# A change to a kernel

A Trainium2 kernel in Tile. Each change is traced through the code before it is run; then its result is given, and at the end why.

## The inputs

The reference program's inputs, by name, type and shape:

~~~text
L0_attn_x: float32 [4, 512, 256]
L0_attn_W_K: float32 [16, 128, 256]
L0_attn_W_Q: float32 [16, 128, 256]
L0_attn_W_V: float32 [16, 128, 256]
L0_attn_W_O: float32 [256, 2048]
L0_ffn_down_w: float32 [256, 128]
L0_ffn_down_b: float32 [128]
L0_ffn_up_w: float32 [128, 256]
L0_ffn_up_b: float32 [256]
L0_ffn_router_w: float32 [256, 8]
L0_ffn_router_b: float32 [8]
L0_ffn_shared_w1: float32 [128, 128]
L0_ffn_shared_b1: float32 [128]
L0_ffn_shared_w2: float32 [128, 128]
L0_ffn_shared_b2: float32 [128]
L0_ffn_core_w: float32 [256, 256]
L0_ffn_core_b: float32 [256]
L0_ffn_e0_w1: float32 [128, 128]
L0_ffn_e0_b1: float32 [128]
L0_ffn_e0_w2: float32 [128, 128]
L0_ffn_e0_b2: float32 [128]
L0_ffn_e1_w1: float32 [128, 256]
L0_ffn_e1_b1: float32 [256]
L0_ffn_e1_w2: float32 [256, 128]
L0_ffn_e1_b2: float32 [128]
L0_ffn_e2_w1: float32 [128, 384]
L0_ffn_e2_b1: float32 [384]
L0_ffn_e2_w2: float32 [384, 128]
L0_ffn_e2_b2: float32 [128]
L0_ffn_e3_w1: float32 [128, 512]
L0_ffn_e3_b1: float32 [512]
L0_ffn_e3_w2: float32 [512, 128]
L0_ffn_e3_b2: float32 [128]
L0_ffn_e4_w1: float32 [128, 128]
L0_ffn_e4_b1: float32 [128]
L0_ffn_e4_w2: float32 [128, 128]
L0_ffn_e4_b2: float32 [128]
L0_ffn_e5_w1: float32 [128, 256]
L0_ffn_e5_b1: float32 [256]
L0_ffn_e5_w2: float32 [256, 128]
L0_ffn_e5_b2: float32 [128]
L0_ffn_e6_w1: float32 [128, 384]
L0_ffn_e6_b1: float32 [384]
L0_ffn_e6_w2: float32 [384, 128]
L0_ffn_e6_b2: float32 [128]
L0_ffn_e7_w1: float32 [128, 512]
L0_ffn_e7_b1: float32 [512]
L0_ffn_e7_w2: float32 [512, 128]
L0_ffn_e7_b2: float32 [128]
L0_c: float32 [4, 256]
L0_wmod: float32 [256, 1536]
~~~

## The kernel

This version passes the check below. Parts that the changes do not touch are left out, as marked.

~~~python
from contextlib import ExitStack
import numpy as np
import concourse.bass as bass
import concourse.tile as tile
from concourse import mybir
from concourse.bass import ts
from concourse.masks import make_causal_mask, make_identity
# ... lines 8 to 13 stand in the diff
PSUM = bass.MemoryType.PSUM
P = 128
B, S, D = 4, 512, 256
H, DH = 16, 128
NT = S // P
DC = D // P
HG = 4
NG = H // HG
L = 128
HID = (128, 256, 384, 512, 128, 256, 384, 512)
E = len(HID)
# ... lines 25 to 30 stand in the diff
U_W1, U_W2, U_LAST, U_CORE, U_DOWN = 0, 5, 10, 11, 12
UP_AT = 2 * P
C_B1, C_B2, C_DOWN = 0, NCH + 1, NCH + 1 + E + 1
C_END = C_DOWN + 1
R_UP, R_CORE, R_ROUTER, R_COST, R_DESC = 0, D, 2 * D, 2 * D + E, 2 * D + 2 * E
R_END = R_DESC + E
E_AT = (256, 0, 384, 768)
E_STEP = 384
E_END = 1280
R = 32
NB = P // R
PAIR_AT = (0, 4, 7, 9)
PAIRS = 10
# ... lines 44 to 49 stand in the diff
    tc: tile.TileContext,
    x: bass.AP,
    wqk: bass.AP,
    wv: bass.AP,
    wo: bass.AP,
    wf: bass.AP,
    router: bass.AP,
    cols: bass.AP,
    rows: bass.AP,
    c_t: bass.AP,
    wmod: bass.AP,
    out: bass.AP,
):
    nc = tc.nc
    const = ctx.enter_context(tc.tile_pool(name="const", bufs=1))
    work = ctx.enter_context(tc.tile_pool(name="work", bufs=2))
    small = ctx.enter_context(tc.tile_pool(name="small", bufs=2))
    psum = ctx.enter_context(tc.tile_pool(name="psum", bufs=2, space=PSUM))
    dram = ctx.enter_context(tc.tile_pool(name="dram", bufs=1, space=bass.MemoryType.DRAM))
    def mm3(o, w, m, start: bool, stop: bool):
        (wh, wl), (mh, ml) = w, m
        nc.tensor.matmul(o, lhsT=wl, rhs=mh, start=start, stop=False)
        nc.tensor.matmul(o, lhsT=wh, rhs=ml, start=False, stop=False)
        nc.tensor.matmul(o, lhsT=wh, rhs=mh, start=False, stop=stop)
    def f32(a: bass.AP) -> bass.AP:
# ... lines 75 to 88 stand in the diff
    def load_x(b: int):
# ... lines 90 to 96 stand in the diff
        nc.sync.dma_start(st, src)
        if tag == "wu":
            u = const.tile([P, 2, 512], F32R, tag=tag, name=nm, bufs=10)
        else:
            u = work.tile([P, 2, 512], F32R, tag=tag, name=nm)
# ... lines 102 to 135 stand in the diff
    nc.vector.memset(mask[:, : NT - 1, :], 0.0)
    make_causal_mask(nc, mask[:, NT - 1, :], mask_val=MASKED)
    maskf = mask.rearrange("p t k -> p (t k)")
    def spread(k: int, n: int) -> bass.AP:
        return ident[:n, k : k + 1].to_broadcast([n, P])
    sc_e = small.tile([P, DC, B], F32, tag="silu_e", name="sc_e")
    nc.scalar.activation(sc_e, cT, AF.Exp, scale=-1.0)
    sc_d = small.tile([P, DC, B], F32, tag="silu_d", name="sc_d")
    nc.vector.tensor_scalar(sc_d, sc_e, 1.0, None, ALU.add)
    sc_r = small.tile([P, DC, B], F32, tag="silu_r", name="sc_r")
# ... lines 146 to 187 stand in the diff
            pg, lhsT=spread(b, B), rhs=gates[:, which, :], start=True, stop=True
        )
        t = const.tile([P, D], F32, tag=f"gate{b}", name=f"gate_{b}_{which}")
        nc.scalar.copy(t, pg)
        return t
    def normed(b: int, which: int):
        st = small.tile([P, NT, 6], F32, tag="st", name=f"st_{b}_{which}")
        mv = small.tile([P, NT, 2], F32, tag="mv", name=f"mv_{b}_{which}")
        for t in range(NT):
            nc.vector.bn_stats(st[:, t, :], xs[b][:, t, :])
# ... lines 198 to 212 stand in the diff
                xn[:, :, t, :],
                xs[b][:, t, :].rearrange("p (c d) -> p c d", c=DC),
                mv[:, t, 0:1],
                rstd[:, t : t + 1],
                ALU.subtract,
                ALU.mult,
            )
        return xn
    def modulated(b: int, which: int, xn):
        hF = xn.rearrange("p c t d -> p c (t d)")
        hi = const.tile([P, DC, S], F32R, tag=f"hTh{b}", name=f"hTh_{b}_{which}")
        lo = const.tile([P, DC, S], F32R, tag=f"hTl{b}", name=f"hTl_{b}_{which}")
        for c in range(DC):
# ... lines 226 to 297 stand in the diff
        tot = small.tile([P, NT], F32, tag="tot", name=f"tot_{b}_{h}", bufs=4)
        inv = small.tile([P, NT], F32, tag="inv", name=f"inv_{b}_{h}", bufs=4)
        for t in range(NT):
            n = (t + 1) * P
            ps = psum.tile([P, S], F32, tag="sc", name=f"ps_{b}_{h}_{t}")
            if t == 0:
                nc.tensor.matmul(ps[:, :n], lhsT=q[0], rhs=k[0], start=True, stop=True)
            else:
                at = ts(t - 1, P)
                mm3(ps[:, :n], (q[1][:, at], q[2][:, at]), (k[1][:, :n], k[2][:, :n]), True, True)
            et = e[:, E_AT[t] : E_AT[t] + n]
            nc.vector.tensor_tensor_reduce(
                out=et,
                in0=ps[:, :n],
                in1=maskf[:, S - n :],
                scale=-SCALE,
                scalar=BIG,
                op0=ALU.add,
                op1=ALU.min,
                accum_out=nm[:, t : t + 1],
            )
# ... lines 319 to 329 stand in the diff
        to = tb.rearrange("p i (n r) -> p n i r", r=R)
        nc.vector.transpose(to[:, 0], blocks[:, E_AT[0] // P])
        for c in range(NT):
            t = max(c, 1)
            n = NT - t
            first = PAIR_AT[c] + t - c
            at, step = E_AT[t] // P + c, E_STEP // P
            nc.vector.transpose(
                to[:, first : first + n], blocks[:, at : at + (n - 1) * step + 1 : step]
            )
        moved = dram.tile([NB, R, NB, X], F32, tag="moved", name=f"moved_{b}_{h}")
# ... lines 341 to 344 left out
        aT = work.tile([P, NB, X], F32, tag="aT", name=f"aT_{b}_{h}", bufs=3)
        nc.sync.dma_start(aT, moved.rearrange("i s a x -> (i s) a x"))
        return aT
    def parted(b: int, h: int, aT):
        hi = work.tile([P, NB, X_LAST], F32R, tag="aTh", name=f"aTh_{b}_{h}")
        full = aT[:, :, :X_LAST]
        nc.scalar.copy(hi, full)
        lo = full.bitcast(F32R)
        rest(nc.gpsimd, lo, full, hi)
        return hi, lo, aT[:, :, X_LAST:]
    def mixed(b: int, h: int, aT):
        hi, lo, last = aT
        vh, vl, vf = vs[b, h // 2]
        d = ts(h % 2, DH)
        pz = psum.tile([P, NB, NT, R], F32, tag="av", name=f"pz_{b}_{h}", bufs=1)
        for c in range(NT - 1):
            s = slice(PAIR_AT[c] * R, PAIR_AT[c + 1] * R)
            mm3(pz[:, :, c:, :], (vh[:, c, d], vl[:, c, d]), (hi[:, :, s], lo[:, :, s]), c == 0, False)
        nc.tensor.matmul(pz[:, :, NT - 1, :], lhsT=vf[:, d], rhs=last, start=False, stop=True)
        zh = work.tile([P, S], F32R, tag="zh", name=f"zh_{b}_{h}", bufs=3)
        zl = work.tile([P, S], F32R, tag="zl", name=f"zl_{b}_{h}", bufs=3)
        by_block = "p (t a r) -> p a t r"
        nc.scalar.copy(zh.rearrange(by_block, a=NB, r=R), pz)
        rest(
            nc.vector,
            zl.rearrange(by_block, a=NB, r=R),
            pz,
            zh.rearrange(by_block, a=NB, r=R),
        )
        return zh, zl
    def pair(a: bass.AP) -> bass.AP:
        return a.unsqueeze(1).to_broadcast([P, 2, a.shape[-1]])
    outs: dict[tuple[int, int], list] = {}
    def project_out(b: int, h: int, z):
        g, j = h // HG, h % HG
        if j == 0:
            outs[b, g] = [
                psum.tile([P, 2, D], F32, tag=f"po{u}", name=f"po_{b}_{g}_{u}", bufs=1)
                for u in range(NT // 2)
            ]
        for u, po in enumerate(outs[b, g]):
            for t in range(2):
                tok = ts(2 * u + t, P)
                mm3(
                    po[:, t, :],
                    (z[0][:, tok], z[1][:, tok]),
                    part(wo_u[h // 2], (h % 2) * D, D),
                    j == 0 and t == 0,
                    j == HG - 1 and t == 1,
                )
            if j == HG - 1:
                tmp = work.tile([P, 2, D], F32, tag="tmp", name=f"tmp_{b}_{g}_{u}")
                nc.vector.tensor_tensor(tmp, po, pair(gate_a[b]), ALU.mult)
                xu = xs[b][:, 2 * u : 2 * u + 2, :]
                nc.gpsimd.tensor_tensor(xu, xu, tmp, ALU.add)
    def each(a: bass.AP) -> bass.AP:
# ... lines 401 to 423 stand in the diff
        nc.scalar.activation(lg, lg, AF.Exp)
        nc.vector.tensor_reduce(sm, lg, AX.X, ALU.add)
        nc.vector.reciprocal(sm, sm)
        nc.vector.tensor_tensor(lg, lg, each(sm), ALU.mult)
        def top(nm):
            m, s, first, hot = t2("m" + nm), t3("s" + nm), t2("f" + nm), t3("h" + nm)
            nc.vector.tensor_reduce(m, lg, AX.X, ALU.max)
            nc.vector.tensor_tensor(s, lg, each(m), ALU.is_equal)
            nc.vector.tensor_tensor(s, s, row(R_DESC), ALU.mult)
            nc.vector.tensor_reduce(first, s, AX.X, ALU.max)
            nc.vector.tensor_tensor(hot, s, each(first), ALU.is_equal)
# ... lines 435 to 440 left out
        nc.scalar.activation(g2, g2, AF.Exp)
        nc.vector.tensor_scalar(g1, g2, 1.0, None, ALU.add)
        nc.vector.reciprocal(g1, g1)
        nc.vector.tensor_mul(g2, g2, g1)
        nc.vector.tensor_tensor(hot1, hot1, each(g1), ALU.mult)
        nc.vector.tensor_tensor(hot2, hot2, each(g2), ALU.mult)
        nc.vector.tensor_tensor(hot1, hot1, hot2, ALU.add)
        gt = small.tile([P, NT, 2, E], F32, tag="r_gt", name=f"r_gt_{b}", bufs=B)
        hi = gt[:, :, 0, :].bitcast(F32R)
        nc.vector.tensor_copy(hi, hot1)
        rest(nc.vector, gt[:, :, 1, :], hot1, hi)
        return gt
# ... lines 453 to 462 stand in the diff
    ]
# ... lines 464 to 492 stand in the diff
            else:
                start_batch(b + 1)
        if b == 0 and h < HG:
            if h + 2 < HG:
                wqk_u[h + 2] = load_unit(wqk[h + 2], f"wqk{h + 2}")
            if h == 0:
# ... lines 499 to 506 stand in the diff
        waiting.append((b, h, turned(b, h, e)))
        if b == B - 1 and h + HG < H:
            wqk_u[h + HG] = load_unit(wqk[h + HG], f"wqk{h + HG}")
            if h % 2 == 0:
                wv_u[(h + HG) // 2] = load_unit(wv[(h + HG) // 2], f"wv{(h + HG) // 2}")
        if b == 0 and h >= HG and h % 2 == 0:
# ... lines 513 to 534 stand in the diff
        )
    def w2(i: int):
# ... lines 537 to 626 stand in the diff
                    rhs=gT,
                    start=True,
                    stop=True,
                )
                spreads[e] = work.tile([P, S], F32, tag="tmp", name=f"spread_{b}_{e}")
# ... lines 632 to 684 stand in the diff
    a = {k.removeprefix("L0_"): np.asarray(v) for k, v in inputs.items()}
    def chunked(w):
        return w.reshape(-1, P, w.shape[1]).transpose(1, 0, 2).reshape(P, -1)
    def heads(w):
        return w.reshape(H, DH, DC, P).transpose(0, 3, 2, 1)
    q, k, v = (heads(a[f"attn_W_{n}"]) for n in "QKV")
    firsts = [a[f"ffn_e{e}_w1"] for e in range(E)] + [a["ffn_shared_w1"]]
    seconds = [a[f"ffn_e{e}_w2"] for e in range(E)] + [a["ffn_shared_w2"]]
    b1s = [a[f"ffn_e{e}_b1"] for e in range(E)] + [a["ffn_shared_b1"]]
    b2s = [a[f"ffn_e{e}_b2"] for e in range(E)] + [a["ffn_shared_b2"]]
    w1 = np.concatenate(firsts, axis=1)
    w2 = np.concatenate([chunked(w) for w in seconds], axis=1)
# ... lines 697 to 734 left out
    arrays, args = {}, []
    for name, v in packed.items():
        v = np.ascontiguousarray(v)
        arrays[f"in_{name}"] = v
        args.append(
            nc.dram_tensor(
# ... lines 741 to 748 left out
~~~

## The check

Each version is built for the chip and then run in the instruction-level simulator with its race detector on. The run must end, and the outputs must be finite and agree with the reference within bounds. A version can fail by a data race, a semaphore race, a deadlock, NaN or inf, wrong values, a read of memory that it has not written, or a refusal by the build. The simulator fills memory that was never written with NaN and refuses most reads of bytes that still belong to an earlier tile. Tile gives a tile its slot at its first write; tiles of one tag take their slots in the order in which the code first writes them, while other ready work may be reordered; a deadlock over slots is found when the kernel is built.

## Change 1, to the kernel above

~~~diff
--- before.py
+++ after.py
@@ -8,6 +8,7 @@
 from concourse._compat import with_exitstack
 F32 = mybir.dt.float32
 F32R = mybir.dt.float32r
+I32 = mybir.dt.int32
 AF = mybir.ActivationFunctionType
 ALU = mybir.AluOpType
 AX = mybir.AxisListType
@@ -25,6 +26,7 @@
 NCH = sum(HID) // P
 COST_LAMBDA = 1e-07
 LN_EPS = 1e-05
+RSQRT_BITS = float(0x5F3759DF)
 SCALE = 1.0 / DH**0.5
 MASKED = -1e10
 BIG = 3e38
@@ -44,6 +46,14 @@
 X = PAIRS * R
 X_LAST = PAIR_AT[NT - 1] * R
 LAG = 3
+LATE_UNITS = (
+    (3, "wu", 0),
+    (9, "e", 1),
+    (U_LAST, "e", 1),
+    (U_CORE, "T", 2),
+    (8, "wu", 4),
+    (4, "wu", 4),
+)
 @with_exitstack
 def adaln_attention_moe_kernel(
     ctx: ExitStack,
@@ -75,14 +85,9 @@
         return a.bitcast(F32)
     def rest(eng, lo, full, hi):
         eng.tensor_tensor(lo, full, f32(hi), ALU.subtract)
+    ctx.enter_context(tc.manual_schedule(engines={mybir.EngineType.PE}))
     cT = const.tile([P, DC, B], F32, tag="cT", name="cT")
     nc.sync.dma_start(cT, c_t.rearrange("(c p) b -> p c b", p=P))
-    wm = {}
-    for n in range(3):
-        for c in range(DC):
-            tag = ("zh", "zl")[c]
-            wm[n, c] = work.tile([P, 512], F32, tag=tag, name=f"wmod_{n}_{c}", bufs=3)
-            nc.sync.dma_start(wm[n, c], wmod[ts(c, P), ts(n, 512)])
     xs = []
     for b in range(B):
         xs.append(const.tile([P, NT, D], F32, tag=f"x{b}", name=f"x{b}"))
@@ -90,7 +95,13 @@
         nc.sync.dma_start(
             xs[b], x[b * S : (b + 1) * S, :].rearrange("(t p) d -> p t d", p=P)
         )
-    def load_unit(src: bass.AP, nm: str, early: bool = False, tag: str = "wu"):
+    wm = {}
+    def load_wm(n: int):
+        for c in range(DC):
+            tag = ("zh", "zl")[c]
+            wm[n, c] = work.tile([P, 512], F32, tag=tag, name=f"wmod_{n}_{c}", bufs=3)
+            nc.sync.dma_start(wm[n, c], wmod[ts(c, P), ts(n, 512)])
+    def load_unit(src: bass.AP, nm: str, early: bool = False, tag: str = "wu", seen=None):
         st = work.tile([P, 512], F32, tag="stage", name=f"st_{nm}")
         n = src.shape[-1]
         st = st[:, :n]
@@ -102,34 +113,65 @@
         hi, lo = u[:, 0, :n], u[:, 1, :n]
         if early:
             nc.scalar.copy(hi, st)
-            rest(nc.vector, lo, st, hi)
         else:
             nc.gpsimd.tensor_scalar(hi, st, 1.0, 1.0, ALU.mult, ALU.mult)
-            rest(nc.gpsimd, lo, st, hi)
+        rest(nc.gpsimd, lo, st, hi)
+        if seen:
+            seen(st)
         return hi, lo
     def part(u, at: int, n: int):
         return u[0][:, at : at + n], u[1][:, at : at + n]
+    later: dict[int, list] = {}
     wqk_u: dict[int, tuple] = {}
     wv_u: dict[int, tuple] = {}
     wo_u: dict[int, tuple] = {}
     wf_u: dict[int, tuple] = {}
-    def load_wf(u: int, tag: str = "wu"):
+    gb1 = const.tile([P, NCH], F32, tag="gb1", name="gb1")
+    cpart = const.tile([P, NCH], F32, tag="cpart", name="cpart")
+    def constant_part(u: int, st: bass.AP):
+        i = (u - U_W2) * 4
+        pc = psum.tile([P, 4], F32, tag="pj", name=f"pc_{u}", bufs=3)
+        for k in range(4):
+            nc.tensor.matmul(
+                pc[:, k : k + 1],
+                lhsT=st[:, ts(k, P)],
+                rhs=gb1[:, i + k : i + k + 1],
+                start=True,
+                stop=True,
+            )
+        nc.vector.tensor_copy(cpart[:, i : i + 4], pc)
+    def load_wf(u: int, tag: str = "wu", at: int | None = None):
+        def constant(st):
+            if at is None:
+                constant_part(u, st)
+            else:
+                later.setdefault(at, []).append((constant_part, u, st))
         wf_u[u] = load_unit(
-            wf[:, u * 512 : min((u + 1) * 512, wf.shape[1])], f"wf{u}", tag=tag
+            wf[:, u * 512 : min((u + 1) * 512, wf.shape[1])],
+            f"wf{u}",
+            tag=tag,
+            seen=constant if U_W2 <= u < U_LAST else None,
         )
+    ct = const.tile([P, C_END], F32, tag="cols", name="cols")
+    nc.gpsimd.dma_start(ct, cols)
+    b1 = ct[:, C_B1:C_B2]
+    nc.scalar.activation(gb1, b1[:, :NCH], AF.Gelu)
     load_x(0)
+    load_wm(0)
     wv_u[0] = load_unit(wv[0], "wv0", True)
     wqk_u[0] = load_unit(wqk[0], "wqk0", True)
+    load_wm(1)
+    load_wm(2)
     wqk_u[1] = load_unit(wqk[1], "wqk1", True)
     for b in range(1, B):
         load_x(b)
-    ct = const.tile([P, C_END], F32, tag="cols", name="cols")
-    nc.gpsimd.dma_start(ct, cols)
     rt = const.tile([P, R_END], F32, tag="rows", name="rows")
     nc.gpsimd.dma_start(rt, rows.partition_broadcast(P))
     router_w = const.tile([P, DC, E], F32, tag="router", name="router")
     nc.gpsimd.dma_start(router_w, router.rearrange("p (c n) -> p c n", n=E))
-    b1 = ct[:, C_B1:C_B2]
+    rw = const.tile([P, DC, 2, E], F32R, tag="rw", name="rw")
+    nc.vector.tensor_copy(rw[:, :, 0, :], router_w)
+    rest(nc.vector, rw[:, :, 1, :], router_w, rw[:, :, 0, :])
     ident = const.tile([P, P], F32, tag="ident", name="ident")
     make_identity(nc, ident)
     mask = const.tile([P, NT, P], F32, tag="mask", name="mask")
@@ -146,42 +188,43 @@
     nc.vector.reciprocal(sc_r, sc_d)
     sc = small.tile([P, DC, B], F32, tag="silu", name="sc")
     nc.vector.tensor_mul(sc, cT, sc_r)
-    modr = []
-    for n in range(3):
-        pm = psum.tile([P, 512], F32, tag="pj", name=f"pm_{n}", bufs=3)
-        for c in range(DC):
-            nc.tensor.matmul(
-                pm[:B, :],
-                lhsT=sc[:, c, :],
-                rhs=wm[n, c],
-                start=(c == 0),
-                stop=(c == DC - 1),
-            )
-        modr.append(work.tile([B, 512], F32, tag="kl" if n else "kh", name=f"modr_{n}"))
-        nc.vector.tensor_copy(modr[n], pm[:B, :])
-    def mod_cols(f: int, n: int) -> bass.AP:
-        return modr[f // 512][:, f % 512 : f % 512 + n]
-    pt = psum.tile([P, 8, B], F32, tag="pj", name="pt_mod", bufs=3)
-    firsts = [0, P, D, D + P, 3 * D, 3 * D + P, 4 * D, 4 * D + P]
-    for i, f in enumerate(firsts):
-        nc.tensor.transpose(pt[:, i, :], mod_cols(f, P), ident[:B, :B])
+    def mod_w(c: int, f: int, n: int) -> bass.AP:
+        return wm[f // 512, c][:, f % 512 : f % 512 + n]
     modT = const.tile([P, 8, B], F32, tag="modT", name="modT")
-    for i in (0, 4):
-        nc.vector.tensor_copy(modT[:, i : i + 2, :], pt[:, i : i + 2, :])
-        nc.vector.tensor_scalar(
-            modT[:, i + 2 : i + 4, :], pt[:, i + 2 : i + 4, :], 1.0, None, ALU.add
-        )
+    def modulation(which: int):
+        pt = psum.tile([P, 4, B], F32, tag="pj", name=f"pt_mod_{which}", bufs=3)
+        for i in range(4):
+            for c in range(DC):
+                nc.tensor.matmul(
+                    pt[:, i, :],
+                    lhsT=mod_w(c, 3 * D * which + i * P, P),
+                    rhs=sc[:, c, :],
+                    start=(c == 0),
+                    stop=(c == DC - 1),
+                )
+        m = modT[:, 4 * which : 4 * which + 4, :]
+        nc.vector.tensor_copy(m[:, :2, :], pt[:, :2, :])
+        nc.vector.tensor_scalar(m[:, 2:, :], pt[:, 2:, :], 1.0, None, ALU.add)
     gates = const.tile([B, 2, D], F32, tag="gates", name="gates")
-    for i, f in enumerate((2 * D, 5 * D)):
-        g = mod_cols(f, D)
-        sgn = work.tile([B, D], F32, tag="tmp", name=f"g_sgn_{i}")
+    def make_gates():
+        pm = psum.tile([B, 2, D], F32, tag="pj", name="pm", bufs=3)
+        for i in range(2):
+            for c in range(DC):
+                nc.tensor.matmul(
+                    pm[:, i, :],
+                    lhsT=sc[:, c, :],
+                    rhs=mod_w(c, (3 * i + 2) * D, D),
+                    start=(c == 0),
+                    stop=(c == DC - 1),
+                )
+        g = work.tile([B, 2, D], F32, tag="kh", name="g_raw")
+        nc.scalar.copy(g, pm)
+        sgn = work.tile([B, 2, D], F32, tag="kl", name="g_sgn")
         nc.vector.tensor_scalar(sgn, g, 0.0, 2.0, ALU.is_ge, ALU.mult)
-        mag = work.tile([B, D], F32, tag="tmp", name=f"g_mag_{i}")
+        mag = work.tile([B, 2, D], F32, tag="tmp", name="g_mag")
         nc.vector.tensor_scalar(mag, g, -1.0, None, ALU.mult)
         nc.vector.scalar_tensor_tensor(mag, mag, 0.25, g, op0=ALU.max, op1=ALU.max)
-        nc.vector.scalar_tensor_tensor(
-            gates[:, i, :], sgn, 1.0, mag, op0=ALU.subtract, op1=ALU.mult
-        )
+        nc.vector.scalar_tensor_tensor(gates, sgn, 1.0, mag, op0=ALU.subtract, op1=ALU.mult)
     def gate_rows(b: int, which: int):
         pg = psum.tile([P, D], F32, tag="pj", name=f"pg_{b}_{which}", bufs=3)
         nc.tensor.matmul(
@@ -198,15 +241,18 @@
             nc.vector.bn_aggr(mv[:, t, :], st[:, t, :])
         ve = small.tile([P, NT], F32, tag="ve", name=f"ve_{b}_{which}")
         nc.vector.tensor_scalar(ve, mv[:, :, 1], LN_EPS, None, ALU.add)
-        r0 = small.tile([P, NT], F32, tag="r0", name=f"r0_{b}_{which}")
-        nc.scalar.activation(r0, ve, AF.Ln)
-        nc.scalar.activation(r0, r0, AF.Exp, scale=-0.5)
-        nt = small.tile([P, NT], F32, tag="nt", name=f"nt_{b}_{which}")
-        nc.vector.tensor_mul(nt, r0, r0)
-        nc.vector.tensor_mul(nt, nt, ve)
-        nc.vector.tensor_scalar(nt, nt, -0.5, 1.5, ALU.mult, ALU.add)
-        rstd = small.tile([P, NT], F32, tag="rstd", name=f"rstd_{b}_{which}")
-        nc.vector.tensor_mul(rstd, r0, nt)
+        half = small.tile([P, NT], I32, tag="half", name=f"half_{b}_{which}")
+        nc.vector.tensor_scalar(half, ve.bitcast(I32), 1, None, ALU.logical_shift_right)
+        bits = small.tile([P, NT], I32, tag="bits", name=f"bits_{b}_{which}")
+        nc.vector.tensor_scalar(bits, half, -1.0, RSQRT_BITS, ALU.mult, ALU.add)
+        rstd = bits.bitcast(F32)
+        for i in range(3):
+            nt = small.tile([P, NT], F32, tag="nt", name=f"nt_{b}_{which}_{i}")
+            nc.vector.tensor_mul(nt, rstd, rstd)
+            nc.vector.scalar_tensor_tensor(nt, nt, -0.5, ve, op0=ALU.mult, op1=ALU.mult)
+            to = small.tile([P, NT], F32, tag="rstd", name=f"rstd_{b}_{which}_{i}")
+            nc.vector.scalar_tensor_tensor(to, nt, 1.5, rstd, op0=ALU.add, op1=ALU.mult)
+            rstd = to
         xn = work.tile([P, DC, NT, P], F32, tag="xn", name=f"xn_{b}_{which}", bufs=1)
         for t in range(NT):
             nc.vector.tensor_scalar(
@@ -226,72 +272,71 @@
             ptr = psum.tile([P, S], F32, tag="pj", name=f"ptn_{b}_{which}_{c}", bufs=3)
             for t in range(NT):
                 nc.tensor.transpose(ptr[:, ts(t, P)], xn[:, c, t, :], ident)
-            nc.vector.tensor_scalar(
-                hF[:, c, :],
-                ptr,
-                modT[:, 4 * which + 2 + c, b : b + 1],
-                modT[:, 4 * which + c, b : b + 1],
-                ALU.mult,
-                ALU.add,
-            )
+            scale = modT[:, 4 * which + 2 + c, b : b + 1]
+            shift = modT[:, 4 * which + c, b : b + 1]
+            if c:
+                nc.scalar.activation(hF[:, c, :], ptr, AF.Identity, bias=shift, scale=scale)
+            else:
+                nc.vector.tensor_scalar(hF[:, c, :], ptr, scale, shift, ALU.mult, ALU.add)
             nc.scalar.copy(hi[:, c, :], hF[:, c, :])
             rest(nc.vector, lo[:, c, :], hF[:, c, :], hi[:, c, :])
-        return hF, hi, lo
+        return hi, lo
     hT: dict[int, tuple] = {}
     gate_a: dict[int, bass.AP] = {}
     vs: dict[tuple[int, int], tuple] = {}
     xns: dict[tuple[int, int], bass.AP] = {}
     def norm_batch(b: int, which: int):
         xns[b, which] = normed(b, which)
+    def gate_attention(b: int):
+        gate_a[b] = gate_rows(b, 0)
     def start_batch(b: int):
-        hT[b] = modulated(b, 0, xns[b, 0])[1:]
-        gate_a[b] = gate_rows(b, 0)
-    def values(b: int, pr: int):
+        hT[b] = modulated(b, 0, xns[b, 0])
+    def values(b: int, pr: int, u: int):
         hh, hl = hT[b]
-        vh = work.tile([P, NT - 1, 2 * DH], F32R, tag="vh", name=f"vh_{b}_{pr}", bufs=3)
-        vl = work.tile([P, NT - 1, 2 * DH], F32R, tag="vl", name=f"vl_{b}_{pr}", bufs=3)
-        vf = work.tile([P, 2 * DH], F32, tag="vf", name=f"vf_{b}_{pr}", bufs=3)
-        for u in range(NT // 2):
-            pv = psum.tile([P, 2, 2 * DH], F32, tag="pj", name=f"pv_{b}_{pr}_{u}", bufs=3)
-            for t in range(2):
-                tok = ts(2 * u + t, P)
-                for c in range(DC):
-                    mm3(
-                        pv[:, t, :],
-                        (hh[:, c, tok], hl[:, c, tok]),
-                        part(wv_u[pr], c * 2 * DH, 2 * DH),
-                        c == 0,
-                        c == DC - 1,
-                    )
-            n = 2 if u == 0 else 1
-            s = slice(2 * u, 2 * u + n)
-            nc.scalar.copy(vh[:, s, :], pv[:, :n, :])
-            rest(nc.vector, vl[:, s, :], pv[:, :n, :], vh[:, s, :])
-            if u:
-                nc.scalar.copy(vf, pv[:, 1, :])
-        vs[b, pr] = vh, vl, vf
-    def project(b: int, h: int):
-        hh, hl = hT[b]
-        got = []
-        for w, nm in enumerate("qk"):
-            pp = psum.tile([P, S], F32, tag="pj", name=f"p{nm}_{b}_{h}", bufs=3)
+        if u == 0:
+            vs[b, pr] = (
+                work.tile([P, NT - 1, 2 * DH], F32R, tag="vh", name=f"vh_{b}_{pr}", bufs=3),
+                work.tile([P, NT - 1, 2 * DH], F32R, tag="vl", name=f"vl_{b}_{pr}", bufs=3),
+                work.tile([P, 2 * DH], F32, tag="vf", name=f"vf_{b}_{pr}", bufs=3),
+            )
+        vh, vl, vf = vs[b, pr]
+        pv = psum.tile([P, 2, 2 * DH], F32, tag="pj", name=f"pv_{b}_{pr}_{u}", bufs=3)
+        for t in range(2):
+            tok = ts(2 * u + t, P)
             for c in range(DC):
                 mm3(
-                    pp,
-                    part(wqk_u[h], (DC * w + c) * DH, DH),
-                    (hh[:, c, :], hl[:, c, :]),
+                    pv[:, t, :],
+                    (hh[:, c, tok], hl[:, c, tok]),
+                    part(wv_u[pr], c * 2 * DH, 2 * DH),
                     c == 0,
                     c == DC - 1,
                 )
-            f = 0 if w else P
-            first = work.tile([P, P], F32, tag=f"{nm}f", name=f"{nm}f_{b}_{h}")
-            hi = work.tile([P, S - f], F32R, tag=f"{nm}h", name=f"{nm}h_{b}_{h}")
-            lo = work.tile([P, S - f], F32R, tag=f"{nm}l", name=f"{nm}l_{b}_{h}")
-            nc.scalar.copy(first, pp[:, :P])
-            nc.scalar.copy(hi, pp[:, f:])
-            rest(nc.vector, lo, pp[:, f:], hi)
-            got.append((first, hi, lo))
-        return got
+        n = 2 if u == 0 else 1
+        s = slice(2 * u, 2 * u + n)
+        nc.scalar.copy(vh[:, s, :], pv[:, :n, :])
+        rest(nc.vector, vl[:, s, :], pv[:, :n, :], vh[:, s, :])
+        if u:
+            nc.scalar.copy(vf, pv[:, 1, :])
+    def project(b: int, h: int, w: int):
+        hh, hl = hT[b]
+        nm = "qk"[w]
+        pp = psum.tile([P, S], F32, tag="pj", name=f"p{nm}_{b}_{h}", bufs=3)
+        for c in range(DC):
+            mm3(
+                pp,
+                part(wqk_u[h], (DC * w + c) * DH, DH),
+                (hh[:, c, :], hl[:, c, :]),
+                c == 0,
+                c == DC - 1,
+            )
+        f = 0 if w else P
+        first = work.tile([P, P], F32, tag=f"{nm}f", name=f"{nm}f_{b}_{h}")
+        hi = work.tile([P, S - f], F32R, tag=f"{nm}h", name=f"{nm}h_{b}_{h}")
+        lo = work.tile([P, S - f], F32R, tag=f"{nm}l", name=f"{nm}l_{b}_{h}")
+        nc.scalar.copy(first, pp[:, :P])
+        nc.scalar.copy(hi, pp[:, f:])
+        rest(nc.vector, lo, pp[:, f:], hi)
+        return first, hi, lo
     def weights(b: int, h: int, q, k):
         e = work.tile([P, E_END], F32, tag="e", name=f"e_{b}_{h}")
         nm = small.tile([P, NT], F32, tag="nmax", name=f"nmax_{b}_{h}", bufs=4)
@@ -319,11 +364,10 @@
             nc.scalar.activation(
                 et, et, AF.Exp, bias=nm[:, t : t + 1], scale=-1.0, accum_out=tot[:, t : t + 1]
             )
-        nc.vector.reciprocal(inv, tot)
-        for t in range(NT):
-            et = e[:, E_AT[t] : E_AT[t] + (t + 1) * P]
-            nc.gpsimd.tensor_scalar(et, et, inv[:, t : t + 1], 1.0, ALU.mult, ALU.mult)
-        return e
+            one = slice(t, t + 1)
+            nc.vector.reciprocal(inv[:, one], tot[:, one])
+            nc.gpsimd.tensor_scalar(et, et, inv[:, one], 1.0, ALU.mult, ALU.mult)
+            yield e
     def turned(b: int, h: int, e):
         tb = work.tile([P, NB, X], F32, tag="T", name=f"T_{b}_{h}")
         blocks = e.rearrange("p (n i s) -> p n i s", i=NB, s=R)
@@ -401,23 +445,25 @@
         return a.unsqueeze(2).to_broadcast([P, NT, E])
     def row(at: int) -> bass.AP:
         return rt[:, at : at + E].unsqueeze(1).to_broadcast([P, NT, E])
-    def route(b: int, hF):
+    def route(b: int, h):
         def t3(nm):
             return small.tile([P, NT, E], F32, tag=f"r_{nm}", name=f"r_{nm}_{b}", bufs=1)
         def t2(nm):
             return small.tile([P, NT], F32, tag=f"r_{nm}", name=f"r_{nm}_{b}", bufs=1)
-        pl = psum.tile([P, NT, E], F32, tag="pj", name=f"pl_{b}", bufs=3)
+        pl = psum.tile([P, NT, 2, E], F32, tag="pj", name=f"pl_{b}", bufs=3)
+        parts = [(c, a) for c in range(DC) for a in h]
         for t in range(NT):
-            for c in range(DC):
+            for i, (c, a) in enumerate(parts):
                 nc.tensor.matmul(
-                    pl[:, t, :],
-                    lhsT=hF[:, c, ts(t, P)],
-                    rhs=router_w[:, c, :],
-                    start=(c == 0),
-                    stop=(c == DC - 1),
+                    pl[:, t].rearrange("p k e -> p (k e)"),
+                    lhsT=a[:, c, ts(t, P)],
+                    rhs=rw[:, c].rearrange("p k e -> p (k e)"),
+                    start=(i == 0),
+                    stop=(i == len(parts) - 1),
                 )
         lg, mx, sm = t3("lg"), t2("mx"), t2("sm")
-        nc.vector.tensor_tensor(lg, pl, row(R_ROUTER), ALU.add)
+        nc.vector.tensor_reduce(lg, pl.rearrange("p t k e -> p t e k"), AX.X, ALU.add)
+        nc.vector.tensor_tensor(lg, lg, row(R_ROUTER), ALU.add)
         nc.vector.tensor_tensor(lg, lg, row(R_COST), ALU.subtract)
         nc.vector.tensor_reduce(mx, lg, AX.X, ALU.max)
         nc.vector.tensor_tensor(lg, lg, each(mx), ALU.subtract)
@@ -453,10 +499,11 @@
     h2T: dict[int, tuple] = {}
     routed: dict[int, bass.AP] = {}
     def before_ffn(b: int):
-        hF, hi, lo = modulated(b, 1, xns[b, 1])
-        h2T[b] = hi, lo
-        routed[b] = route(b, hF)
+        h2T[b] = modulated(b, 1, xns[b, 1])
+    def choose(b: int):
+        routed[b] = route(b, h2T[b])
     norm_batch(0, 0)
+    modulation(0)
     start_batch(0)
     order = [
         (b, h) for g in range(NG) for b in range(B) for h in range(g * HG, (g + 1) * HG)
@@ -464,29 +511,27 @@
     N = len(order)
     waiting = []
     done = []
-    def project_next(n: int):
-        b, h = order[n]
-        if h % 2 == 0:
-            values(b, h // 2)
-        return project(b, h)
-    later: dict[int, list] = {}
     def finish(n: int, b: int, h: int, z):
         project_out(b, h, z)
         if h == H - 1:
             later.setdefault(n + 1, []).append((norm_batch, b, 1))
-            later.setdefault(n + 2, []).append((before_ffn, b))
+            later.setdefault(n + 3, []).append((before_ffn, b))
+            later.setdefault(n + 4, []).append((choose, b))
     def part_one(k: int):
         b, h, aT = waiting[k]
         waiting[k] = b, h, parted(b, h, aT)
-    qk = project_next(0)
+    b, h = order[0]
+    values(b, h // 2, 0)
+    q, k = project(b, h, 0), project(b, h, 1)
+    later[1] = [(make_gates,)]
+    for b in range(B):
+        later[2 + b] = [(gate_attention, b)]
+    later[2 + B] = [(modulation, 1)]
     for n, (b, h) in enumerate(order):
-        e = weights(b, h, *qk)
-        for f, *args in later.pop(n, ()):
-            f(*args)
-        if len(waiting) > 1:
-            part_one(-2)
-        if done:
-            finish(n, *done.pop())
+        scores = weights(b, h, q, k)
+        nb, nh = order[n + 1] if n + 1 < N else (None, None)
+        next(scores)
+        next(scores)
         if n < B * HG and n % HG < 2 and b + 1 < B:
             if n % HG == 0:
                 norm_batch(b + 1, 0)
@@ -499,8 +544,22 @@
                 wv_u[1] = load_unit(wv[1], "wv1")
             if h in (1, 2):
                 wo_u[h - 1] = load_unit(wo[h - 1], f"wo{h - 1}")
-        if n + 1 < N:
-            qk = project_next(n + 1)
+        if nb is not None:
+            q = project(nb, nh, 0)
+        next(scores)
+        if nb is not None:
+            k = project(nb, nh, 1)
+        e = next(scores)
+        for f, *args in later.pop(n, ()):
+            f(*args)
+        if len(waiting) > 1:
+            part_one(-2)
+        if h % 2 == 0:
+            values(b, h // 2, 1)
+        elif nb is not None:
+            values(nb, nh // 2, 0)
+        if done:
+            finish(n, *done.pop())
         if len(waiting) == LAG:
             db, dh, aT = waiting.pop(0)
             done.append((db, dh, mixed(db, dh, aT)))
@@ -513,22 +572,8 @@
             u = h // 2
             wo_u[u] = load_unit(wo[u], f"wo{u}")
         if b == B - 1 and h + HG >= H:
-            for u in ((U_DOWN, 0), (5,), (1, 6), (2,))[h + HG - H]:
-                load_wf(u)
-    for k in range(-2, 0):
-        part_one(k)
-    for n, w in enumerate(waiting, N):
-        for f, *args in later.pop(n, ()):
-            f(*args)
-        finish(n, *done.pop())
-        done.append((*w[:2], mixed(*w)))
-    n = N + len(waiting)
-    finish(n, *done.pop())
-    for k in sorted(later):
-        for f, *args in later[k]:
-            f(*args)
-    for u, tag in ((7, "wu"), (3, "wu"), (8, "wu"), (4, "wu"), (9, "e"), (U_LAST, "e"), (U_CORE, "T")):
-        load_wf(u, tag)
+            for u in ((U_DOWN, 0), (1, 5), (6,), (2, 7))[h + HG - H]:
+                load_wf(u, at=n + 1)
     def w1(i: int):
         return part(wf_u[U_W1 + i // 4], (i % 4) * P, P) if i < NCH else part(
             wf_u[U_LAST], 0, P
@@ -537,90 +582,134 @@
         return part(wf_u[U_W2 + i // 4], (i % 4) * P, P) if i < NCH else part(
             wf_u[U_LAST], P, P
         )
-    gb1 = const.tile([P, NCH], F32, tag="gb1", name="gb1")
-    nc.scalar.activation(gb1, b1[:, :NCH], AF.Gelu)
-    gb1s = const.tile([P, NCH, 2], F32R, tag="gb1s", name="gb1s")
-    nc.vector.tensor_copy(gb1s[:, :, 0], gb1)
-    rest(nc.vector, gb1s[:, :, 1], gb1, gb1s[:, :, 0])
     chunks = [(e, c) for e, n in enumerate(HID) for c in range(n // P)]
-    pc = psum.tile([P, E, 2], F32, tag="pj", name="pc", bufs=3)
-    for i, (e, c) in enumerate(chunks):
-        for k, w in enumerate(w2(i)):
-            nc.tensor.matmul(
-                pc[:, e, :],
-                lhsT=w,
-                rhs=gb1s[:, i, :],
-                start=(c == 0 and k == 0),
-                stop=(c == HID[e] // P - 1 and k == 1),
-            )
     cexp = const.tile([P, E], F32, tag="cexp", name="cexp")
-    nc.vector.tensor_reduce(cexp, pc, AX.X, ALU.add)
-    csum = small.tile([P, 2], F32, tag="csum", name="csum")
-    nc.vector.tensor_reduce(csum[:, 0:1], cexp, AX.X, ALU.add)
-    nc.vector.tensor_reduce(csum[:, 1:2], ct[:, C_B2 : C_B2 + E], AX.X, ALU.add)
     cvec = const.tile([P, 1], F32, tag="cvec", name="cvec")
-    nc.vector.tensor_tensor(cvec, csum[:, 0:1], csum[:, 1:2], ALU.add)
-    nc.vector.scalar_tensor_tensor(
-        cvec, ct[:, C_B2 + E : C_B2 + E + 1], 0.1, cvec, op0=ALU.mult, op1=ALU.add
-    )
+    def constant_of(e: int):
+        i = chunks.index((e, 0))
+        nc.vector.tensor_reduce(
+            cexp[:, e : e + 1], cpart[:, i : i + HID[e] // P], AX.X, ALU.add
+        )
+    def constant_of_all():
+        csum = small.tile([P, 2], F32, tag="csum", name="csum", bufs=1)
+        nc.vector.tensor_reduce(csum[:, 0:1], cexp, AX.X, ALU.add)
+        nc.vector.tensor_reduce(csum[:, 1:2], ct[:, C_B2 : C_B2 + E], AX.X, ALU.add)
+        nc.vector.tensor_tensor(cvec, csum[:, 0:1], csum[:, 1:2], ALU.add)
+        nc.vector.scalar_tensor_tensor(
+            cvec, ct[:, C_B2 + E : C_B2 + E + 1], 0.1, cvec, op0=ALU.mult, op1=ALU.add
+        )
     both = const.tile([2 * E, E], F32R, tag="both", name="both")
     nc.vector.tensor_tensor(both, ident[: 2 * E, :E], ident[: 2 * E, E : 2 * E], ALU.add)
     obias = rt[:, R_UP:R_CORE]
     nc.vector.tensor_tensor(obias, rt[:, R_UP:R_CORE], rt[:, R_CORE:R_ROUTER], ALU.add)
-    def ffn(b: int):
+    def before_chunks(b: int):
         hh, hl = h2T[b]
         pd = psum.tile([P, S], F32, tag="pj", name=f"pd_{b}", bufs=3)
         for c in range(DC):
             mm3(pd, part(wf_u[U_DOWN], c * L, L), (hh[:, c, :], hl[:, c, :]), c == 0, c == DC - 1)
-        gf = work.tile([P, S], F32, tag="stage", name=f"gf_{b}")
+        gf = work.tile([P, S], F32, tag="aTh", name=f"gf_{b}")
         nc.scalar.activation(gf, pd, AF.Gelu, bias=ct[:, C_DOWN : C_DOWN + 1])
         ghh = work.tile([P, S], F32R, tag="vh", name=f"ghh_{b}", bufs=3)
         ghl = work.tile([P, S], F32R, tag="vl", name=f"ghl_{b}", bufs=3)
         nc.vector.tensor_copy(ghh, gf)
         rest(nc.vector, ghl, gf, ghh)
-        hF = work.tile([P, DC, S], F32, tag="T", name=f"h2F_{b}")
-        gxh = work.tile([P, DC, S], F32R, tag="aTh", name=f"gxh_{b}")
-        gxl = work.tile([P, DC, S], F32R, tag="aT", name=f"gxl_{b}", bufs=3)
-        for c in range(DC):
-            nc.gpsimd.tensor_tensor(hF[:, c, :], f32(hh[:, c, :]), f32(hl[:, c, :]), ALU.add)
-            nc.scalar.activation(hF[:, c, :], hF[:, c, :], AF.Gelu)
-            nc.gpsimd.tensor_scalar(gxh[:, c, :], hF[:, c, :], 1.0, 1.0, ALU.mult, ALU.mult)
-            rest(nc.gpsimd, gxl[:, c, :], hF[:, c, :], gxh[:, c, :])
         pgt = psum.tile([2 * E, NT, P], F32, tag="pj", name=f"pgt_{b}", bufs=3)
         for t in range(NT):
             nc.tensor.transpose(
                 pgt[:, t, :], routed[b][:, t].rearrange("p k e -> p (k e)"), ident
             )
-        gT = work.tile([2 * E, S], F32R, tag="kh", name=f"gT_{b}")
+        gT = work.tile([2 * E, S], F32R, tag="stage", name=f"gT_{b}")
         nc.vector.tensor_copy(gT, pgt.rearrange("e t p -> e (t p)"))
+        return ghh, ghl, gT
+    prepared: dict[int, tuple] = {}
+    def ffn(b: int):
+        hh, hl = h2T[b]
+        if b == 0:
+            prepared[b] = before_chunks(b)
+        ghh, ghl, gT = prepared[b]
         oacc = work.tile([P, S], F32, tag="kh", name=f"oacc_{b}")
         waiting = []
         accs = {}
+        spreads = {}
+        shared = (NCH, E, 0, 1)
+        order = [(i, e, c, HID[e] // P) for i, (e, c) in enumerate(chunks)]
+        order = [shared, *order] if b else [*order, shared]
+        last = order[-1][1]
+        mixed_out = []
         def second(i, e, c, n, act):
             if c == 0:
-                accs[e] = psum.tile([P, S], F32, tag=f"po{e % 2}", name=f"acc_{b}_{e}", bufs=1)
-            mm3(accs[e], w2(i), act, c == 0, c == n - 1)
+                accs[e] = psum.tile(
+                    [P, S],
+                    F32,
+                    tag=f"po{e % 2}" if b else "pj",
+                    name=f"acc_{b}_{e}",
+                    bufs=1 if b else 3,
+                )
+            acc = accs[e]
+            mm3(acc, w2(i), act, c == 0, c == n - 1)
             if c < n - 1:
                 return
+            if b == 0 and e < E:
+                constant_of(e)
+            if e == last:
+                oF = work.tile([P, S], F32, tag="kl", name=f"oF_{b}")
+                oh = work.tile([P, S], F32R, tag="kh", name=f"oh_{b}")
+                ol = work.tile([P, S], F32R, tag="kl", name=f"ol_{b}")
+                mixed_out.extend((oh, ol))
+                pieces = 2 if b == B - 1 else 1
+                for k in range(pieces):
+                    s = slice(k * S // pieces, (k + 1) * S // pieces)
+                    if e == E:
+                        nc.vector.scalar_tensor_tensor(
+                            oF[:, s], acc[:, s], 0.1, oacc[:, s], op0=ALU.mult, op1=ALU.add
+                        )
+                    else:
+                        nc.vector.scalar_tensor_tensor(
+                            oF[:, s],
+                            acc[:, s],
+                            cexp[:, e : e + 1],
+                            spreads[e][:, s],
+                            op0=ALU.subtract,
+                            op1=ALU.mult,
+                        )
+                        nc.vector.tensor_tensor(oF[:, s], oF[:, s], oacc[:, s], ALU.add)
+                    nc.vector.tensor_copy(oh[:, s], oF[:, s])
+                    rest(nc.vector, ol[:, s], oF[:, s], oh[:, s])
+                return
             if e == E:
-                nc.vector.scalar_tensor_tensor(
-                    oacc, accs[e], 0.1, oacc, op0=ALU.mult, op1=ALU.add
-                )
+                nc.vector.tensor_scalar(oacc, acc, 0.1, cvec, ALU.mult, ALU.add)
                 return
             to = oacc
-            if e:
+            if e or b:
                 to = work.tile([P, S], F32, tag="kl", name=f"part_{b}_{e}")
             nc.vector.scalar_tensor_tensor(
-                to, accs[e], cexp[:, e : e + 1], spreads[e], op0=ALU.subtract, op1=ALU.mult
-            )
-            if e:
+                to, acc, cexp[:, e : e + 1], spreads[e], op0=ALU.subtract, op1=ALU.mult
+            )
+            if e or b:
                 nc.gpsimd.tensor_tensor(oacc, oacc, to, ALU.add)
-        spreads = {}
-        for i in range(NCH + 1):
-            e, c = chunks[i] if i < NCH else (E, 0)
-            n = HID[e] // P if i < NCH else 1
+            if b == 0 and e == E - 1:
+                constant_of_all()
+                nc.gpsimd.tensor_scalar(oacc, oacc, cvec, 1.0, ALU.add, ALU.mult)
+        gxh = work.tile([P, DC, S], F32R, tag="aT", name=f"gxh_{b}", bufs=3)
+        gxl = work.tile([P, DC, S], F32R, tag="aT", name=f"gxl_{b}", bufs=3)
+        def rest_of_inputs():
+            hF = work.tile([P, DC, S], F32, tag="T", name=f"h2F_{b}")
+            for c in range(DC):
+                nc.gpsimd.tensor_tensor(hF[:, c, :], f32(hh[:, c, :]), f32(hl[:, c, :]), ALU.add)
+                nc.scalar.activation(hF[:, c, :], hF[:, c, :], AF.Gelu)
+                nc.gpsimd.tensor_scalar(gxh[:, c, :], hF[:, c, :], 1.0, 1.0, ALU.mult, ALU.mult)
+                rest(nc.gpsimd, gxl[:, c, :], hF[:, c, :], gxh[:, c, :])
+        def gate_outputs():
+            gate_b = gate_rows(b, 1)
+            gbias = work.tile([P, D], F32, tag="vf", name=f"gbias_{b}", bufs=3)
+            nc.gpsimd.tensor_tensor(gbias, obias, gate_b, ALU.mult)
+            for u in range(NT // 2):
+                xu = xs[b][:, 2 * u : 2 * u + 2, :]
+                nc.gpsimd.tensor_tensor(xu, xu, pair(gbias), ALU.add)
+            return gate_b
+        for k, (i, e, c, n) in enumerate(order):
             if e < E and c == 0:
-                psp = psum.tile([P, S], F32, tag="av", name=f"psp_{b}_{e}", bufs=1)
+                psp = psum.tile([P, S], F32, tag="pj", name=f"psp_{b}_{e}", bufs=3)
                 nc.tensor.matmul(
                     psp,
                     lhsT=both[:, e : e + 1].to_broadcast([2 * E, P]),
@@ -632,53 +721,97 @@
                 nc.scalar.copy(spreads[e], psp)
             ph = psum.tile([P, S], F32, tag="sc", name=f"ph_{b}_{i}")
             mm3(ph, w1(i), (ghh, ghl), True, True)
-            if len(waiting) == 2:
-                second(*waiting.pop(0))
-            hid = work.tile([P, S], F32, tag="stage", name=f"hid_{b}_{i}")
+            hid = work.tile(
+                [P, S], F32, tag="xn" if b and k % 3 == 2 else "aTh", name=f"hid_{b}_{i}",
+                bufs=1 if b and k % 3 == 2 else 2,
+            )
             nc.scalar.activation(hid, ph, AF.Gelu, bias=b1[:, i : i + 1])
-            ah = work.tile([P, S], F32R, tag="zh", name=f"ah_{b}_{i}", bufs=3)
-            al = work.tile([P, S], F32R, tag="zl", name=f"al_{b}_{i}", bufs=3)
+            at = "v" if k % 4 == 3 else "z"
+            ah = work.tile([P, S], F32R, tag=f"{at}h", name=f"ah_{b}_{i}", bufs=3)
+            al = work.tile([P, S], F32R, tag=f"{at}l", name=f"al_{b}_{i}", bufs=3)
             nc.vector.tensor_copy(ah, hid)
             rest(nc.vector, al, hid, ah)
+            if len(waiting) == 3:
+                second(*waiting.pop(0))
             waiting.append((i, e, c, n, (ah, al)))
-        for w in waiting:
-            second(*w)
-        oF = work.tile([P, S], F32, tag="kl", name=f"oF_{b}")
-        nc.scalar.activation(oF, oacc, AF.Identity, bias=cvec)
-        oh = work.tile([P, S], F32R, tag="zh", name=f"oh_{b}", bufs=3)
-        ol = work.tile([P, S], F32R, tag="zl", name=f"ol_{b}", bufs=3)
-        nc.vector.tensor_copy(oh, oF)
-        rest(nc.vector, ol, oF, oh)
-        gate_b = gate_rows(b, 1)
+            if k == 8:
+                rest_of_inputs()
+            if k == 14:
+                gate_b = gate_outputs()
+            if k == 16 and b + 1 < B:
+                prepared[b + 1] = before_chunks(b + 1)
+            yield
+        second(*waiting.pop(0))
+        pys = []
         for u in range(NT // 2):
-            py = psum.tile([P, 2, D], F32, tag="pj", name=f"py_{b}_{u}", bufs=3)
+            pys.append(psum.tile([P, 2, D], F32, tag="pj", name=f"py_{b}_{u}", bufs=3))
             for t in range(2):
                 tok = ts(2 * u + t, P)
                 for c in range(DC):
                     mm3(
-                        py[:, t, :],
+                        pys[u][:, t, :],
                         (gxh[:, c, tok], gxl[:, c, tok]),
                         part(wf_u[U_CORE], c * D, D),
-                        c == 0,
+                        c == 0 and t == 0,
                         False,
                     )
+            second(*waiting.pop(0))
+        yield
+        oh, ol = mixed_out
+        for u, py in enumerate(pys):
+            y = work.tile([P, 2, D], F32, tag="tmp", name=f"y_{b}_{u}")
+            xu = xs[b][:, 2 * u : 2 * u + 2, :]
+            r0 = b * S + 2 * u * P
+            for t in range(2):
+                tok = ts(2 * u + t, P)
                 mm3(
-                    py[:, t, :],
-                    (oh[:, tok], ol[:, tok]),
-                    part(wf_u[U_LAST], UP_AT, D),
-                    False,
-                    True,
+                    py[:, t, :], (oh[:, tok], ol[:, tok]), part(wf_u[U_LAST], UP_AT, D), False, t == 1
                 )
-            y = work.tile([P, 2, D], F32, tag="tmp", name=f"y_{b}_{u}")
-            nc.vector.tensor_tensor(y, py, pair(obias), ALU.add)
-            nc.vector.tensor_tensor(y, y, pair(gate_b), ALU.mult)
-            nc.gpsimd.tensor_tensor(y, y, xs[b][:, 2 * u : 2 * u + 2, :], ALU.add)
-            r0 = b * S + 2 * u * P
-            nc.sync.dma_start(
-                out[r0 : r0 + 2 * P, :].rearrange("(t p) d -> p t d", p=P), y
-            )
-    for b in range(B):
-        ffn(b)
+            if b < B - 1:
+                nc.vector.tensor_tensor(y, py, pair(gate_b), ALU.mult)
+                nc.gpsimd.tensor_tensor(y, y, xu, ALU.add)
+                nc.sync.dma_start(
+                    out[r0 : r0 + 2 * P, :].rearrange("(t p) d -> p t d", p=P), y
+                )
+            else:
+                for t in range(2):
+                    nc.vector.tensor_tensor(y[:, t, :], py[:, t, :], gate_b, ALU.mult)
+                    nc.vector.tensor_tensor(y[:, t, :], y[:, t, :], xu[:, t, :], ALU.add)
+                    nc.sync.dma_start(out[r0 + t * P : r0 + (t + 1) * P, :], y[:, t, :])
+        yield
+    def all_ffn():
+        before = None
+        for b in range(B):
+            f = ffn(b)
+            for i in range(NCH + 2):
+                next(f)
+                yield
+                if i == 3 and before:
+                    next(before)
+                    yield
+            before = f
+        next(before)
+        yield
+    part_one(-2)
+    steps = all_ffn()
+    n = N
+    for _ in steps:
+        for f, *args in later.pop(n, ()):
+            f(*args)
+        if done:
+            finish(n, *done.pop())
+        if waiting:
+            db, dh, aT = waiting.pop(0)
+            done.append((db, dh, mixed(db, dh, aT)))
+        if n == N:
+            part_one(-1)
+        for u, tag, at in LATE_UNITS:
+            if at == n - N:
+                load_wf(u, tag, n + 1)
+        next(steps, None)
+        if n > N + LAG:
+            next(steps, None)
+        n += 1
 def kernel(**inputs):
     import concourse.bacc as _bacc
     from concourse.bass_utils import run_bass_kernel_spmd as _run
~~~

### Trace

1. Hunks in order.
- `I32`, `RSQRT_BITS`, `LATE_UNITS` are added, and `manual_schedule(engines={PE})` is entered.
- `wm` loads move into `load_wm`, on tags zh/zl with three slots each.
- `load_unit` gains `seen`. `constant_part` uses a `pj` bank, `gb1` and `cpart`. `rw` splits the router weights.
- `modulation` and `make_gates` replace `modr`; they use pj, modT, kh, kl, tmp.
- `normed` takes an integer seed for rstd; `modulated` uses ScalarE for c=1.
- `values` and `project` are split, `weights` becomes a generator, and `route` works on split parts.
- The head loop is reordered. `gf` moves from tag stage to aTh, `gT` from kh to stage, hid to aTh or xn, and gxh/gxl to aT.
- `ffn` becomes a generator with early `py`; the attention tail is interleaved through `for _ in steps`.

2. Is the seed legal and finite? `half` is an I32 view of ve shifted right by one. `bits = -1*half + RSQRT_BITS` is arithmetic in fp32, as the Trainium skill's VectorE page says. Values near 5e8 to 1.6e9 round by at most about 64, a tiny error in the mantissa. Three Newton steps follow: nt = -0.5*r*r*ve, then r*(nt+1.5). Tag rstd has two slots; trip 2 reads slot 0 and writes slot 1, and trip 3 reads slot 1 and writes slot 0 after the last reader of trip 1. Closed.

3. Who writes the modulation bytes? `modulation(0)` needs columns 0 to 511 (shift and scale), from wm[0]. `modulation(1)` starts at 768, so its four 128-column blocks cover 768 to 1279, from wm[1] and wm[2]. The gates read 512 to 767 and 1280 to 1535. All three pairs are loaded. The zh/zl slots hold wm_0 to wm_2, so zh for head 0 reuses wm_0, last read by `modulation(0)`. `mixed` for head 0 runs at n=3, head 1 at n=4 and head 2 at n=5.
Does zh_1 at n=4 wait for wm_1, which `later[6]` reads? Slots come from those that are free: zh_0 may take wm_0's slot at n=3. Head 0's zh is read at `finish` on n=4, which precedes `mixed` of head 1 in that trip, so zh_1 can take the same slot. Head 2 repeats this at n=5. At n=6 `modulation(1)` comes first. No cycle.

4. PSUM sums. pj 3, sc 2, av 1, po0 1 and po1 1 make eight banks. In `py`, `start` is set only for `c == 0 and t == 0`. The PSUM page of the Trainium skill says such a matmul clears the bits of the whole bank over its quadrants, so the t=1 half overwrites on its first write and accumulates afterwards. Both halves stay right while the later `up` products are added. `route` reduces `[P,NT,2,E]` over k, giving hi plus lo products for both parts of h. Values hold.

5. Constants. `constant_part` reads `st` (F32) against gb1 (F32), and gb1's activation stands ahead of all loads. For unit 5, `later[n+1]` runs before that trip's new loads. At N+1 or later, st_9 keeps one stage slot until its product, and U_LAST's stage tile waits; the PE needs neither in between. gT_0 holds the other slot. Closed.

6. wu slots. Ten: wo4 and wo5 are free in the last group, giving room for DOWN and 0. Units 1, 5, 6, 2, 7 and 3 take the six slots of wqk12..15, wv6 and wv7. Units 8 and 4 load at step 4, after `finish` of head N-1 at N+3, by which time wo6 and wo7 are free. Consistent.

7. Tag aTh, two slots (`work` has `bufs=2`, and neither `hi` of `parted` nor `gf` gives its own count). Which heads hold them at the end of the head loop? Trip n calls `part_one(-2)` on waiting [n-3, n-2, n-1], so it writes aTh of head n-2, and then mixes head n-3. First trips: n=2 parts head 0, n=3 parts head 1 and mixes head 0. Last trip, n=N-1: parts head N-3, mixes head N-4. Waiting is then [N-3, N-2, N-1].

8. After the loop, `part_one(-2)` writes aTh of head N-2 into the slot of N-4. The two slots now belong to N-3 and N-2. Their readers are only the matmuls `mm3(pz..., (hi[:, :, s], lo[:, :, s]), ...)` in `mixed`.

9. When does the FFN start relative to those? `for _ in steps:` advances the generator before the body of its first trip. That advance enters `ffn(0)`, calls `before_chunks(0)` and runs k=0 up to `yield`. Code order on TensorE is thus: pd, transposes pgt, psp_0, `mm3(ph, w1(i), (ghh, ghl), True, True)`, and only then, in the body, `mixed(N-3)`. `finish` before it does not touch aTh.

10. What does ph_0 need? ghh is copied from `gf`, and `gf = work.tile([P, S], F32, tag="aTh", ...)` is first written by the Gelu activation on pd. That first write needs an aTh slot. Both are held: N-3 until `mixed(N-3)`, N-2 until `mixed(N-2)`, one trip later. Could the scheduler move `mixed(N-3)` ahead of ph_0? `ctx.enter_context(tc.manual_schedule(engines={mybir.EngineType.PE}))` fixes TensorE to the written order, by its name and argument. The Trainium skill also says TensorE's matmuls start and complete in program order.

11. The cycle: gf_0 waits for the slot of head N-3; that slot waits for `mixed(N-3)`; `mixed(N-3)` stands behind ph_0; ph_0 waits for ghh_0, which waits for gf_0. In the old text gf used stage and the tail was drained before any `ffn`, so neither edge existed. Could another slot serve? The lo part sits in aT (a bitcast of `full`), a different tag. No third slot exists.

12. Do the remaining places hold? hid_0 on aTh alone would only wait for `mixed(N-3)`, since nothing on TensorE ahead of `mixed(N-3)` needs hid_0. The spreads use two tmp slots: spreads[2] at k=3 waits for spreads[0], whose accumulator is finished by the `second` of the same trip after ph_3, and psp_2 holds only one pj bank. No cycle there. At the end of b=0, py_0 and py_1 hold two pj banks and acc_7 then acc_E use the third in turn. That closes too.

13. Weighing: values, flags and most slot chains hold. The aTh chain forms a cycle on every order that keeps TensorE's written sequence. The forecast is a deadlock over slots, found when the kernel is built; the remaining doubt is how strictly the manual schedule binds TensorE.

Verdict before the run: it deadlocks (chance of passing: 20 in 100).

### Result

The version deadlocked.

~~~text
DeadlockException: Deadlock detected!
Tile gf_0_8546 (needed by I-8547, InstActivation from kernel.py::611) is waiting for a slot of tag 'aTh' of pool 'work' (bufs=2); all of that tag's slots are held by aTh_3_13_8472, aTh_3_14_8536.
Tile st_wf3_8650 (needed by I-8651, InstDMACopy from kernel.py::108) is waiting for a slot of tag 'stage' of pool 'work' (bufs=2); all of that tag's slots are held by gT_0_8557, st_wf7_8526.
If the tiles on a line above must be live at the same time, raise bufs= for their tag or give some of them another tag.
  line 878, in kernel: with tile.TileContext(nc, schedule_with_timeline_sim=True) as tc:
~~~

## Trying a fix

Step 11 found this fault. gf_0 is the Gelu output on 'aTh' (bufs=2), held by aTh_3_13 and aTh_3_14, the heads N-3 and N-2. The 'stage' line follows from it: st_wf7 waits for its constant_part in later[N], written behind ph_0 too. gf needs a slot outside 'aTh'; 'xn' is idle there.

~~~diff
--- before.py
+++ after.py
@@ -608,5 +608,5 @@
         for c in range(DC):
             mm3(pd, part(wf_u[U_DOWN], c * L, L), (hh[:, c, :], hl[:, c, :]), c == 0, c == DC - 1)
-        gf = work.tile([P, S], F32, tag="aTh", name=f"gf_{b}")
+        gf = work.tile([P, S], F32, tag="xn", name=f"gf_{b}", bufs=1)
         nc.scalar.activation(gf, pd, AF.Gelu, bias=ct[:, C_DOWN : C_DOWN + 1])
         ghh = work.tile([P, S], F32R, tag="vh", name=f"ghh_{b}", bufs=3)
~~~

xn_1_1 is read before the tail and xn_2_1 is written only after gf_0, so gf_0 gets its slot, ph_0 runs, and mixed and constant_part(7) follow. gf_1 at k=16 comes after xn_3_1 is read; later gf tiles share 'xn' with short-lived hid tiles. hid_0 may wait for mixed of N-3 without holding TensorE. The space total stays. The risk is a hidden cycle over 'tmp', 'zh' or 'pj' in the long interleaved tail. Chance of passing: 77 in 100.

The patched version passed the check.

The pass confirms that `gf` on `aTh` was the fault and that no second one was hidden; the patched version was not run on a chip. The patch cures the fault and keeps the interleaving of the change. It gives up the second slot for `gf`, which now shares the one `xn` slot with `normed` and some `hid` tiles. `hid_0_0` still waits for `mixed` of head N-3 on `aTh`; giving it a tag with a free slot would end this wait.

## Why change 1 failed

The rule comes from the message: a tile's first write waits until one of its tag's slots is free. None of them can become free when, for every slot of the tag, the instructions that free it stand, on an engine whose order is fixed by hand, behind one that needs the waiting tile. Before the change the head tail was drained before any `ffn`, so the matmuls of `mixed` stood ahead of everything that reads `gf`.

On a chip. The build stops while the instructions are being ordered, so no program exists and nothing reaches a chip.

The trace in hindsight. Steps 7 to 11 decided it: they name the tag, both holders and the wait chain through `ph_0`. The message confirms the tag and both holders; the chain follows from the code, and the pass of the patched version, which changes only the slot of `gf`, bears it out.

Three side remarks are false. Step 1 lists `gxl` among the tiles that move to `aT`, but the old lines already put it there; only `gxh` moves. Step 8 says the readers of the `aTh` tiles are only the matmuls in `mixed`, but `rest(nc.gpsimd, lo, full, hi)` in `parted` reads `hi` too. Step 5 says "gb1's activation stands ahead of all loads", but the `cT` and `cols` loads stand before it; it is ahead of the `load_unit` and `load_wm` calls. The finding rests on none of them.

The result is consistent with step 13's open doubt being settled: TensorE kept its written order. Step 5 treated the `stage` tag only for unit 5 and from the unit 9 load on, and did not foresee the `st_wf3` line, a consequence of the same cycle. Step 12's closures on `tmp` and `pj` were not reached by the failing run; the patched version passed with those lines unchanged.

To carry over. When a tile moves to another pool tag and an engine's order is fixed by hand, list who holds that tag's slots at the tile's first write, and check that the instructions freeing them are not written behind something that needs the new tile. Check also which tiles later fill the tag: on `xn` they are soon read, while on `e` units 9 and `U_LAST` would hold both slots before `gf_1`.
